# A change to a kernel

A Trainium2 kernel in raw Bass. Each change is traced through the code before it is run; then its result is given, and at the end why.

## The inputs

The reference program's inputs, by name, type and shape:

~~~text
x: float32 [2, 512, 256]
ctx_1024: float32 [2, 1024, 256]
L0_xattn_Wq: float32 [16, 256, 16]
L0_xattn_bq: float32 [16, 16]
L0_xattn_Wk: float32 [16, 256, 16]
L0_xattn_bk: float32 [16, 16]
L0_xattn_Wv: float32 [16, 256, 16]
L0_xattn_bv: float32 [16, 16]
L0_xattn_Wo: float32 [256, 256]
L0_xattn_bo: float32 [256]
L0_ffn_router_w: float32 [8, 256]
L0_ffn_w_fc: float32 [8, 256, 1024]
L0_ffn_b_fc: float32 [8, 1024]
L0_ffn_w_proj: float32 [8, 1024, 256]
L0_ffn_b_proj: float32 [8, 256]
~~~

## The kernel

This version passes the check below. Parts that the changes do not touch are left out, as marked.

~~~python
from contextlib import ExitStack
import numpy as np
import concourse.bass as bass
from concourse import mybir
# ... lines 5 to 10 stand in the diff
P = 128
BANK = 512
EPS = 1e-5
PART_PAIRS = [(0, 0), (0, 1), (0, 2), (1, 0), (1, 1), (2, 0)]
class Lane:
    def __init__(self, sem):
        self.sem = sem
        self.count = 0
        self.program = []
        self.passed = {}
    def do(self, fn):
        self.program.append(fn)
    def done(self, fn):
        self.count += 1
        self.program.append(lambda e: fn(e).then_inc(self.sem, 1))
        return (self.sem, self.count)
    def dma(self, fn, sem):
        sem.count += 16
        self.program.append(lambda e: fn(e).then_inc(sem.sem, 16))
        return (sem.sem, sem.count)
    def wait(self, *tokens):
        for sem, value in tokens:
            if self.passed.get(id(sem), 0) < value:
                self.passed[id(sem)] = value
                self.program.append(lambda e, s=sem, v=value: e.wait_ge(s, v))
    def step(self, fn):
        token = self.done(fn)
        self.wait(token)
        return token
    def emit(self, engine):
        for fn in self.program:
            fn(engine)
class DmaCount:
# ... lines 44 to 56 stand in the diff
    ST = S // P
    KT = TB // P
    HG = 4
    NG = H // HG
    HPM = P // D
    NPART = 3
# ... lines 63 to 68 stand in the diff
            return ctx.enter_context(nc.sbuf_tensor(name, shape, dt))
# ... lines 70 to 76 stand in the diff
        prob = ctx_p[:, :].rearrange("p (r h s) -> p r h s", r=2, h=HG)
        wq_sb, wk_sb, wv_sb, wo_sb = (sb(n, [P, EC, E]) for n in ("wq_sb", "wk_sb", "wv_sb", "wo_sb"))
        bq_sb, bk_sb = sb("bq_sb", [P, EC]), sb("bk_sb", [P, EC])
        bv_sb, bo_sb = sb("bv_sb", [P, E]), sb("bo_sb", [P, E])
        k_stack = sb("k_stack", [P, B, H, TB], BF16)
        q_stack = sb("q_stack", [P, H, N], BF16)
        v_ones = sb("v_ones", [P, TT, H, 2 * D])
        parts = sb("parts", [P, 2, NPART, 1024], BF16)
        rest = sb("rest", [P, 2, 1024])
        ident = sb("ident", [P, P])
        ident_b = sb("ident_b", [P, P], BF16)
        eps_sb = sb("eps_sb", [P, 1])
        stats = sb("stats", [P, NT, 6])
        mv = sb("mv", [P, NT, 2])
        rstd = sb("rstd", [P, NT])
# ... lines 92 to 118 stand in the diff
        pe, dve, act, pool, sp = (Lane(sem("s_" + n)) for n in ("pe", "dve", "act", "pool", "sp"))
# ... lines 120 to 125 stand in the diff
            return w.rearrange("(c p) n -> p c n", p=P)
        got_wk = [sp.dma(lambda e: e.dma_start(wk_sb[:, :, :], w2(wk)), d_wk),
                  sp.dma(lambda e: e.dma_start(bk_sb[:, :], bk), d_wk)][-1]
        got_ctx = [sp.dma(lambda e: e.dma_start(ctxT[:, :, 0:TB], cv[:, :, 0:TB]), d_ctx[0])]
        got_x = act.dma(lambda e: e.dma_start(x_sb[:, :, :], x.rearrange("(i p) e -> p i e", p=P)), d_x)
        got_wq = [act.dma(lambda e: e.dma_start(wq_sb[:, :, :], w2(wq)), d_wq),
                  act.dma(lambda e: e.dma_start(bq_sb[:, :], bq), d_wq)][-1]
        got_ctx.append(sp.dma(lambda e: e.dma_start(ctxT[:, :, TB:T], cv[:, :, TB:T]), d_ctx[1]))
# ... lines 134 to 141 stand in the diff
            pool.step(lambda e, m=m: e.memset(m[:, :], 0.0))
            made_ident = pool.step(lambda e, m=m: e.affine_select(
                out=m[:, :], in_=m[:, :], compare_op=ALU.not_equal, fill=1.0, base=0,
                pattern=[[-1, P]], channel_multiplier=1))
        pair_of_ones = float(np.array([0x3F803F80], np.uint32).view(np.float32)[0])
        made_key_ones = pool.step(lambda e: e.memset(
# ... lines 148 to 154 stand in the diff
                dve.step(lambda e, i=i: e.bn_stats(stats[:, i, :], src[:, i, :]))
                last = dve.done(lambda e, i=i: e.bn_aggr(mv[:, i, :], stats[:, i, :]))
            act.wait(last, made_ident)
            std = act.done(lambda e: e.activation(rstd[:, :], mv[:, :, 1], ACT.Sqrt, bias=eps_sb[:, :]))
# ... lines 159 to 165 stand in the diff
            made = []
            for n in range(N // BANK):
                for c in range(EC):
                    bank = banks[(n * EC + c) % len(banks)]
                    pe.wait(*free.get(bank, []), made_ident)
                    for j in range(BANK // P):
                        i = n * (BANK // P) + j
                        pe.wait(ready[i])
                        last = pe.done(lambda e, bank=bank, j=j, i=i, c=c: e.transpose(
                            ps[:, bank, j * P:(j + 1) * P], src[:, i, c * P:(c + 1) * P], ident[:, :]))
                    eng = act if c else dve
                    eng.wait(last)
                    if c:
                        t = act.done(lambda e, bank=bank, n=n, c=c: e.activation(
                            dst[:, c, n * BANK:(n + 1) * BANK], ps[:, bank, :], ACT.Copy))
                    else:
                        t = dve.done(lambda e, bank=bank, n=n, c=c: e.tensor_copy(
                            dst[:, c, n * BANK:(n + 1) * BANK], ps[:, bank, :]))
                    free[bank] = [t]
                    made.append(t)
            return made
        free = {}
        d_parts = [dsem("d_parts0"), dsem("d_parts1")]
        d_stack = [dsem(f"d_stack{n}") for n in range(EC * (B + 1))]
        part_rows = [nc.dram_tensor(f"part_rows{n}", [NPART, P, 1024], BF16, kind="Internal").ap()
                     for n in range(EC * (B + 1))]
        parts_read = [None, None]
        blocks = 0
        def project(w, bias, src, cols, m, ready, stack):
            nonlocal blocks
            r = blocks % 2
            b0 = 2 * r
            blocks += 1
            pe.wait(*ready, *free.get(b0, []), *free.get(b0 + 1, []))
            for n in range(2):
                for c in range(EC):
                    last = pe.done(lambda e, n=n, c=c: e.matmul(
                        ps[:, b0 + n, :], w[:, c, m * P:(m + 1) * P],
                        src[:, c, cols + n * BANK:cols + (n + 1) * BANK], start=c == 0, stop=c == EC - 1))
            block = ps[:, b0:b0 + 2, :].rearrange("p a b -> p (a b)")
            act.wait(last)
            if parts_read[r]:
                act.wait(parts_read[r])
            p1 = act.done(lambda e: e.activation(parts[:, r, 0, :], block, ACT.Identity, bias=bias[:, m:m + 1]))
            dve.wait(p1)
            left = dve.step(lambda e: e.scalar_tensor_tensor(
                rest[:, r, :], block, bias[:, m:m + 1], parts[:, r, 0, :], ALU.add, ALU.subtract))
            free[b0] = free[b0 + 1] = [left]
            act.wait(left)
            p2 = act.done(lambda e: e.activation(parts[:, r, 1, :], rest[:, r, :], ACT.Copy))
            dve.wait(p2)
            p3 = dve.done(lambda e: e.tensor_tensor(
                parts[:, r, 2, :], rest[:, r, :], parts[:, r, 1, :], ALU.subtract))
            sp.wait(p1, p2, p3)
            slot = blocks - 1
            kept = sp.dma(lambda e: e.dma_start(
                part_rows[slot].rearrange("a (d h) t -> (d h) a t", d=D), parts[:, r, :, :]), d_parts[r])
            parts_read[r] = kept
            sp.wait(kept)
            return stack(part_rows[slot].rearrange("a (d h) t -> (a d) h t", d=D), m)
        k_ready, q_ready = {}, {}
        def fill(dst, src, rows, first, m):
            n = src.shape[0] if rows is None else rows.stop - rows.start
            return sp.dma(lambda e: e.dma_start(
                dst[first:first + n, m * HPM:(m + 1) * HPM, :], src if rows is None else src[rows]), d_stack[blocks - 1])
        def stack_keys(b):
            return lambda src, m: [fill(k_stack[:, b, :, :], src, slice(0, D * n), D * first, m)
                                   for first, n in ((0, 3), (3, 2), (5, 1))][-1]
        def stack_queries(src, m):
            return [fill(q_stack, src, slice(D * part, D * (part + 1)), D * g, m)
                    for g, (part, _) in enumerate(PART_PAIRS)][-1]
        def k_block(b, m):
            k_ready[b, m] = project(wk_sb, bk_sb, ctxT, b * TB, m, [got_wk, got_ctx[b]], stack_keys(b))
        def q_block(m):
            q_ready[m] = project(wq_sb, bq_sb, xT, 0, m, [got_wq] + xT_made, stack_queries)
        act.wait(got_wk)
        k_block(0, 0)
        xT_made = transpose_rows(xn, xT, normed, [4, 5, 6, 7], free)
        act.wait(got_wq)
        q_block(0)
# ... lines 246 to 250 left out
        for t in range(TT):
            bank = 6 + t % 2
            pe.wait(*free.get(bank, []))
            for c in range(EC):
                last = pe.done(lambda e, t=t, c=c, bank=bank: e.matmul(
                    ps[:, bank, 0:E], ctxT[:, c, t * P:(t + 1) * P], wv_sb[:, c, :], start=c == 0, stop=c == EC - 1))
            act.wait(last)
            v_made = act.done(lambda e, t=t, bank=bank: e.activation(
                v_ones[:, t, :, 0:D], ps[:, bank, 0:E].rearrange("p (h d) -> p h d", h=H), ACT.Copy))
            free[bank] = [v_made]
        groups = B * NG
        units = [(g, hh, i, n) for g in range(groups) for hh in range(HG) for i in range(ST) for n in range(TB // BANK)]
        per_group = len(units) // groups
        per_step = per_group // KT
        LEAD = per_group + per_group // 2
        emitted = 0
        max_read = [free.get(MAX_BANKS, []), free.get(MAX_BANKS + 1, [])]
        neg_made, negT_ready = {}, {}
        d_neg = [dsem("d_neg0"), dsem("d_neg1")]
        misc_read = free.get(MISC, [])
        def heads(g):
            return [HG * (g % NG) + hh for hh in range(HG)]
        def max_unit():
            nonlocal emitted
            g, hh, i, n = units[emitted]
            b, h = g // NG, heads(g)[hh]
            s = emitted % 2
            bank = MAX_BANKS + s
            pe.wait(k_ready[b, h // HPM], q_ready[h // HPM], *max_read[s])
            q0 = b * S + i * P
            made = pe.done(lambda e: e.matmul(ps[:, bank, :], q_stack[0:STACK, h, q0:q0 + P],
                                              k_stack[0:STACK, b, h, n * BANK:(n + 1) * BANK], start=True, stop=True))
            dve.wait(made)
            t = dve.done(lambda e: e.tensor_reduce(mx_half[:, g % 2, hh * ST + i, n:n + 1], ps[:, bank, :],
                                                   AX_X, ALU.max))
            max_read[s] = [t]
            emitted += 1
            if emitted % per_group == 0:
                negate(g, t)
        def negate(g, last_max):
            r = g % 2
            nf = neg_f[:, r, :]
            dve.wait(last_max)
            dve.step(lambda e: e.tensor_reduce(nf, mx_half[:, r, :, :], AX_X, ALU.max, negate=True))
            if g >= 1:
                dve.wait(neg_transposed[g - 1])
            for part in range(NPART):
                view = neg_p[:, :, part, :].rearrange("p i h -> p h i")
                src = nf.rearrange("p (h i) -> p h i", h=HG)
                t = dve.step(lambda e, v=view, s=src: e.tensor_copy(v, s))
                if part < NPART - 1:
                    dve.step(lambda e, v=view, s=src: e.tensor_tensor(s, s, v, ALU.subtract))
            neg_made[g] = t
        neg_transposed = {}
        def spread_max(g):
            nonlocal misc_read
            r = g % 2
            bankT = ps[0:NPART * HG, MISC, 0:S // 2].bitcast(BF16)
            pe.wait(neg_made[g], made_ident, *misc_read)
            for i in range(ST):
                t = pe.done(lambda e, i=i: e.transpose(
                    bankT[:, i * P:(i + 1) * P], neg_p[:, i, :, :].rearrange("p a h -> p (a h)"), ident_b[:, :]))
            neg_transposed[g] = t
            act.wait(t)
            if g >= 2:
                act.wait(negT_ready[g - 2])
            moved = act.done(lambda e: e.activation(negT[:, r, :], bankT, ACT.Copy))
            misc_read = [moved]
            sp.wait(moved)
            b = g // NG
            for hh, h in enumerate(heads(g)):
                negT_ready[g] = sp.dma(lambda e, hh=hh, h=h: e.dma_start(
                    q_stack[STACK:STACK + NPART, h, b * S:(b + 1) * S], negT[hh:NPART * HG:HG, r, :]), d_neg[r])
        exp_done = {}
        pv_done = {}
        st_read = [free.get(0, []) + free.get(1, []), free.get(2, []) + free.get(3, [])]
        def score_pair(g, j, u):
            b = g // NG
            step = g * KT + j
            pe.wait(made_key_ones, negT_ready[g], *st_read[u])
            for a in range(2):
                h = heads(g)[2 * u + a]
                made = pe.done(lambda e, a=a, h=h: e.matmul(
                    ps[:, ST_BANKS + 2 * u + a, :], k_stack[0:STACK + NPART, b, h, j * P:(j + 1) * P],
                    q_stack[0:STACK + NPART, h, b * S:(b + 1) * S], start=True, stop=True))
            act.wait(made)
            if step >= 2:
                act.wait(pv_done[step - 2])
            t = act.done(lambda e: e.activation(
                prob[:, step % 2, 2 * u:2 * u + 2, :], ps[:, ST_BANKS + 2 * u:ST_BANKS + 2 * u + 2, :],
                ACT.Exp, scale=float(SCALE)))
            st_read[u] = [t]
            exp_done[step, u] = t
        o_read = free.get(O_BANK, [])
        def weighted_values(step):
            nonlocal o_read
            g, j = step // KT, step % KT
            b = g // NG
            pe.wait(v_made, made_v_ones, exp_done[step, 0], exp_done[step, 1])
            if j == 0:
                pe.wait(*o_read)
            for hh, h in enumerate(heads(g)):
                t = pe.done(lambda e, hh=hh, h=h: e.matmul(
                    ps[2 * D * hh:2 * D * (hh + 1), O_BANK, :], v_ones[:, b * KT + j, h, :],
                    prob[:, step % 2, hh, :], start=j == 0, stop=j == KT - 1))
            pv_done[step] = t
            if j == KT - 1:
# ... lines 358 to 364 stand in the diff
            nonlocal misc_read
            b = g // NG
            pe.wait(o_moved[g], *misc_read)
            for i in range(ST):
                t = pe.done(lambda e, i=i: e.transpose(
                    ps[:, MISC, i * P:(i + 1) * P], oT[:, i * P:(i + 1) * P], ident[:, :]))
            oT_read[g] = t
            rows = ps[:, MISC, :].rearrange("p (i h d) -> p i h d", i=ST, h=HG)
            h0 = HG * (g % NG) * D
            dst = xn[:, b * ST:(b + 1) * ST, h0:h0 + HG * D].rearrange("p i (h d) -> p i h d", h=HG)
            rs = rsum[:, :].rearrange("p (i h) -> p i h", i=ST)
            dve.wait(t)
            dve.step(lambda e: e.reciprocal(rs, rows[:, :, :, D]))
            for i in range(ST):
                a = dve.done(lambda e, i=i: e.tensor_tensor(
                    dst[:, i, :, :], rows[:, i, :, 0:D],
                    rs[:, i, :].unsqueeze(2).to_broadcast([P, HG, D]), ALU.mult))
            attn_made[g] = a
            misc_read = [a]
        for _ in range(LEAD):
            max_unit()
            if emitted == per_group + 4:
                spread_max(0)
        for step in range(groups * KT):
            g, j = step // KT, step % KT
            score_pair(g, j, 0)
            for k in range(per_step):
                if k == per_step // 2:
                    score_pair(g, j, 1)
                if emitted < len(units):
                    max_unit()
            if step >= 1:
                weighted_values(step - 1)
            if j == 2 and g >= 1:
                normalise(g - 1)
            if j == 5 and g + 1 < groups:
# ... lines 401 to 412 stand in the diff
        attnT_made = transpose_rows(xn, xT, attn_bv, [0, 1, 2, 3], free)
        x1_made = []
        for i in range(NT):
            bank = 4 + i % 4
            pe.wait(*free[bank], *attnT_made)
            for c in range(EC):
                last = pe.done(lambda e, i=i, c=c, bank=bank: e.matmul(
                    ps[:, bank, 0:E], xT[:, c, i * P:(i + 1) * P], wo_sb[:, c, :], start=c == 0, stop=c == EC - 1))
            dve.wait(last, x_bo)
            t = dve.done(lambda e, i=i, bank=bank: e.tensor_tensor(
                x_sb[:, i, :], ps[:, bank, 0:E], x_sb[:, i, :], ALU.add))
            free[bank] = [t]
            x1_made.append(t)
        h2_made = layernorm(x_sb, [[t] for t in x1_made])
        h2T_made = transpose_rows(xn, xT, h2_made, [0, 1, 2, 3], free)
        pe.wait(*h2T_made, *free[4], got_misc)
        for i in range(NT):
            for c in range(EC):
                last = pe.done(lambda e, i=i, c=c: e.matmul(
                    ps[:, 4, i * NE:(i + 1) * NE], xT[:, c, i * P:(i + 1) * P], router_sb[:, c, :],
                    start=c == 0, stop=c == EC - 1))
        lg = ps[:, 4, 0:NT * NE].rearrange("p (i e) -> p i e", i=NT)
        def over_experts(t):
            return t.unsqueeze(2).to_broadcast([P, NT, NE])
        dve.wait(last, made_consts)
        dve.step(lambda e: e.tensor_reduce(red[:, :], lg, AX_X, ALU.max))
        t = dve.step(lambda e: e.tensor_tensor(logit[:, :, :], lg, over_experts(red[:, :]), ALU.subtract))
        free[4] = [t]
        act.wait(t)
        t = act.done(lambda e: e.activation(gate[:, :, :], logit[:, :, :], ACT.Exp))
        dve.wait(t)
        dve.step(lambda e: e.tensor_reduce(red[:, :], gate[:, :, :], AX_X, ALU.add))
        dve.step(lambda e: e.reciprocal(red[:, :], red[:, :]))
        dve.step(lambda e: e.tensor_tensor(gate[:, :, :], gate[:, :, :], over_experts(red[:, :]), ALU.mult))
        for i in range(NT):
            dve.step(lambda e, i=i: e.max(top8[:, i, :], gate[:, i, :]))
            dve.step(lambda e, i=i: e.max_index(idx8[:, i, :], top8[:, i, :], gate[:, i, :]))
        dve.step(lambda e: e.tensor_copy(idxf[:, :, :], idx8[:, :, 0:2]))
        dve.step(lambda e: e.tensor_tensor(red[:, :], top8[:, :, 0], top8[:, :, 1], ALU.add))
        dve.step(lambda e: e.reciprocal(red[:, :], red[:, :]))
        dve.step(lambda e: e.tensor_tensor(top8[:, :, 0:2], top8[:, :, 0:2],
                                           red[:, :].unsqueeze(2).to_broadcast([P, NT, 2]), ALU.mult))
# ... lines 455 to 469 stand in the diff
            free[bank] = [t]
            pe.wait(t)
        y_made = [None] * NT
        for i in range(NT):
            bank = 4 + i % 4
            pe.wait(*free[bank])
            last = pe.done(lambda e, i=i, bank=bank: e.matmul(
                ps[:, bank, 0:E], combT[:, i * P:(i + 1) * P], b_pr_sb[:, :], start=True, stop=True))
            dve.wait(last)
# ... lines 479 to 531 stand in the diff
        block.scalar(lambda e: act.emit(e))
        block.vector(lambda e: dve.emit(e))
        block.tensor(lambda e: pe.emit(e))
def kernel(x, ctx_1024, L0_xattn_Wq, L0_xattn_bq, L0_xattn_Wk, L0_xattn_bk, L0_xattn_Wv, L0_xattn_bv,
           L0_xattn_Wo, L0_xattn_bo, L0_ffn_router_w, L0_ffn_w_fc, L0_ffn_b_fc, L0_ffn_w_proj, L0_ffn_b_proj):
    import concourse.bacc as bacc
    from concourse.bass_utils import run_bass_kernel_spmd
    def columns(w):
# ... lines 540 to 546 stand in the diff
    arrays = {
        "x": x.reshape(-1, x.shape[-1]),
        "ctx_t": np.asarray(ctx_1024).reshape(-1, x.shape[-1]).T,
        "wq": by_dim(L0_xattn_Wq).reshape(x.shape[-1], -1), "bq": by_dim(L0_xattn_bq).reshape(2, P).T,
        "wk": by_dim(L0_xattn_Wk).reshape(x.shape[-1], -1), "bk": by_dim(L0_xattn_bk).reshape(2, P).T,
# ... lines 552 to 565 stand in the diff
~~~

## The check

Each version is built for the chip and then run in the instruction-level simulator with its race detector on. The run must end, and the outputs must be finite and agree with the reference within bounds. A version can fail by a data race, a semaphore race, a deadlock, NaN or inf, wrong values, a read of memory that it has not written, or a refusal by the build. The simulator fills memory that was never written with NaN and refuses most reads of bytes that still belong to an earlier tile.

## Change 1, to the kernel above

~~~diff
--- before.py
+++ after.py
@@ -5,6 +5,7 @@
 F32 = mybir.dt.float32
 BF16 = mybir.dt.bfloat16
 U32 = mybir.dt.uint32
+I32 = mybir.dt.int32
 ALU = mybir.AluOpType
 ACT = mybir.ActivationFunctionType
 AX_X = mybir.AxisListType.X
@@ -44,13 +45,13 @@
     def __init__(self, sem):
         self.sem = sem
         self.count = 0
-def xattn_moe_block(nc, x, ctx_t, wq, bq, wk, bk, wv, bv, wo, bo, router_t, w_fc, b_fc, w_proj, b_proj, out):
+def xattn_moe_block(nc, x, ctx_t, wq, bq, wk, bk, wv, bv, wo, bo, router_t, w1, w_proj, b_proj, out):
     N, E = x.shape
     T = ctx_t.shape[1]
     B = 2
     S, TB = N // B, T // B
     H, D = 16, 16
-    NE, _, HID = w_fc.shape
+    NE, HID, _ = w_proj.shape
     EC = E // P
     NT = N // P
     TT = T // P
@@ -63,6 +64,10 @@
     STACK = D * len(PART_PAIRS)
     HC = HID // P
     SCALE = 1.0 / np.sqrt(D)
+    TOKEN = E + NE
+    ROW = TOKEN + 8
+    TOP = 2
+    SLOTS = TOP * N // P + NE - 1
     ctx = ExitStack()
     with ctx:
         def sb(name, shape, dt=F32):
@@ -70,7 +75,7 @@
         def sem(name):
             return ctx.enter_context(nc.semaphore(name))
         x_sb = sb("x_sb", [P, NT, E])
-        xn = sb("xn", [P, NT, E])
+        xn = sb("xn", [P, NT, ROW])
         xT = sb("xT", [P, EC, N])
         ctx_p = sb("ctx_p", [P, EC * T])
         ctxT = ctx_p[:, :].rearrange("p (c t) -> p c t", c=EC)
@@ -92,27 +97,70 @@
         mx_half = sb("mx_half", [P, 2, HG * ST, 2])
         neg_f = sb("neg_f", [P, 2, HG * ST])
         neg_p = sb("neg_p", [P, ST, NPART, HG], BF16)
-        negT = sb("negT", [NPART * HG, 2, S], BF16)
-        oT = sb("oT", [P, S])
+        negT = rest[0:NPART * HG, 1, S:2 * S].bitcast(BF16).rearrange("p (r s) -> p r s", r=2)
+        oT = rest[:, 1, 0:S]
         rsum = sb("rsum", [P, ST * HG])
-        k0 = k_stack[:, 0, :, :].rearrange("p h t -> p (h t)").bitcast(F32)
-        half = EC * HID
-        w_fc_sb = [k0[:, r * 2 * half:r * 2 * half + half].rearrange("p (c h) -> p c h", c=EC) for r in range(2)]
-        w_pr_sb = [k0[:, r * 2 * half + half:(r + 1) * 2 * half].rearrange("p (c n) -> p c n", c=HC) for r in range(2)]
+        keys = k_stack[:, :, :, :].rearrange("p b h t -> p (b h t)").bitcast(F32)
+        w_pr_sb = keys[:, 0:NE * HC * E]
+        W1 = EC * HID + HC
         vflat = v_ones[:, :, :, :].rearrange("p t h d -> p (t h d)")
-        hidT = [vflat[:, r * HC * S:(r + 1) * HC * S].rearrange("p (c s) -> p c s", c=HC) for r in range(2)]
-        b_fc_sb = sb("b_fc_sb", [P, NE, HC])
+        W1_BUFS = vflat.shape[1] // W1
+        w1_sb = [vflat[:, r * W1:(r + 1) * W1] for r in range(W1_BUFS)]
+        qflat = q_stack[:, :, :].rearrange("p h t -> p (h t)").bitcast(F32)
+        X_BUFS = 3
+        sizes = [ROW] * X_BUFS + [E] * 2 + [HC * P] * 2 + [E] * 2
+        starts = [sum(sizes[:n]) for n in range(len(sizes))]
+        assert starts[-1] + sizes[-1] <= qflat.shape[1]
+        pieces = [qflat[:, a:a + n] for a, n in zip(starts, sizes)]
+        row_sb, pieces = pieces[:X_BUFS], pieces[X_BUFS:]
+        rowT = [v.rearrange("p (c t) -> p c t", c=EC) for v in pieces[0:2]]
+        hidT = [v.rearrange("p (c t) -> p c t", c=HC) for v in pieces[2:4]]
+        y_sb = pieces[4:6]
         b_pr_sb = sb("b_pr_sb", [NE, E])
+        spare = parts[:, :, :, :].rearrange("p r a t -> p (r a t)").bitcast(F32)
+        used = 0
+        def late(shape, dt=F32):
+            nonlocal used
+            n = int(np.prod(shape[1:]))
+            view = spare[:, used:used + n]
+            used += n
+            view = view if dt == F32 else view.bitcast(dt)
+            axes = "abcd"[:len(shape) - 1]
+            return view.rearrange(f"p ({' '.join(axes)}) -> p {' '.join(axes)}", **dict(zip(axes, shape[1:])))
         router_sb = sb("router_sb", [P, EC, NE])
-        logit = sb("logit", [P, NT, NE])
-        gate = sb("gate", [P, NT, NE])
-        red = sb("red", [P, NT])
-        top8 = sb("top8", [P, NT, 8])
-        idx8 = sb("idx8", [P, NT, 8], U32)
-        idxf = sb("idxf", [P, NT, 2])
+        logit = late([P, NT, NE])
+        gate = late([P, NT, NE])
+        red = late([P, NT])
+        top8 = late([P, NT, 8])
+        idx8 = late([P, NT, 8], U32)
+        idxf = late([P, NT, 2])
         iota_e = sb("iota_e", [P, NE])
-        hot = sb("hot", [P, 2, NT, NE])
-        comb = sb("comb", [P, NT, NE])
+        hot = late([P, 2, NT, NE])
+        chosen = late([P, NT, NE])
+        before = late([P, NT, NE])
+        place = late([P, NT, NE])
+        picked = late([P, NT, NE])
+        slot_f = late([P, TOP, NT])
+        slot = late([P, TOP, NT], U32)
+        count = late([P, NE])
+        multiples = sb("multiples", [P, NE, NT])
+        over = late([P, NE, NT])
+        tiles = late([P, NE])
+        ends = late([P, NE])
+        upto = sb("upto", [P, NE, NE])
+        upto_t = late([P, NE, NE])
+        number = sb("number", [P, SLOTS, NE])
+        passed = late([P, SLOTS, NE + 1])
+        mine = late([P, SLOTS, NE])
+        expert_f = late([P, SLOTS])
+        expert = late([P, SLOTS], I32)
+        earlier = sb("earlier", [P, P])
+        ones = sb("ones", [P, P])
+        blank = sb("blank", [P, ROW])
+        token_i = sb("token_i", [P, NT + 1], I32)
+        wt = sb("wt", [P, 2, NE])
+        weight = sb("weight", [P, 2])
+        token_u = sb("token_u", [P, X_BUFS], U32)
         combT = rest[0:NE, 0, :]
         ps = ctx.enter_context(nc.psum_tensor("ps", [P, 8, BANK], F32))
         ST_BANKS, MAX_BANKS, O_BANK, MISC = 0, 4, 6, 7
@@ -120,6 +168,9 @@
         def dsem(name):
             return DmaCount(sem(name))
         d_x, d_wk, d_wq, d_wv, d_misc, d_out = (dsem(n) for n in ("d_x", "d_wk", "d_wq", "d_wv", "d_misc", "d_out"))
+        d_blank, d_pr, d_sent, d_y0, d_add = (dsem(n) for n in ("d_blank", "d_pr", "d_sent", "d_y0", "d_add"))
+        d_w1 = [dsem(f"d_w1_{r}") for r in range(W1_BUFS)]
+        d_row = [dsem(f"d_row{r}") for r in range(X_BUFS)]
         d_ctx = [dsem(f"d_ctx{b}") for b in range(B)]
         cv = ctx_t.rearrange("(c p) t -> p c t", p=P)
         def w2(w):
@@ -134,8 +185,7 @@
         got_wv = sp.dma(lambda e: e.dma_start(wv_sb[:, :, :], w2(wv)), d_wv)
         for dst, src in ((wo_sb[:, :, :], w2(wo)),
                          (bv_sb[:, :], bv.partition_broadcast(P)), (bo_sb[:, :], bo.partition_broadcast(P)),
-                         (router_sb[:, :, :], w2(router_t)), (b_pr_sb[:, :], b_proj),
-                         (b_fc_sb[:, :, :], b_fc)):
+                         (router_sb[:, :, :], w2(router_t)), (b_pr_sb[:, :], b_proj)):
             got_misc = sp.dma(lambda e, d=dst, s=src: e.dma_start(d, s), d_misc)
         pool.step(lambda e: e.memset(eps_sb[:, :], EPS))
         for m in (ident, ident_b):
@@ -148,7 +198,25 @@
             k_stack[STACK:STACK + NPART, :, :, :].rearrange("p b h t -> p (b h t)").bitcast(F32), pair_of_ones))
         made_v_ones = pool.step(lambda e: e.memset(v_ones[:, :, :, D:2 * D], 1.0))
         for k in range(NE):
-            made_consts = pool.step(lambda e, k=k: e.memset(iota_e[:, k:k + 1], float(k)))
+            pool.step(lambda e, k=k: e.memset(iota_e[:, k:k + 1], float(k)))
+        for k in range(NT):
+            pool.step(lambda e, k=k: e.memset(multiples[:, :, k:k + 1], float(P * k)))
+        for j in range(SLOTS):
+            pool.step(lambda e, j=j: e.memset(number[:, j, :], float(j)))
+        for m in (upto, earlier, ones):
+            pool.step(lambda e, m=m: e.memset(m[:], 1.0))
+        pool.step(lambda e: e.affine_select(out=upto[:, :, :], in_=upto[:, :, :], compare_op=ALU.is_ge, fill=0.0,
+                                            base=0, pattern=[[1, NE], [-1, NE]], channel_multiplier=0))
+        pool.step(lambda e: e.affine_select(out=earlier[:, :], in_=earlier[:, :], compare_op=ALU.is_ge, fill=0.0,
+                                            base=-1, pattern=[[1, P]], channel_multiplier=-1))
+        pool.step(lambda e: e.memset(blank[:, :], 0.0))
+        pool.step(lambda e: e.iota(token_i[:, :], pattern=[[P, NT + 1]], base=0, channel_multiplier=1))
+        made_consts = pool.step(lambda e: e.tensor_copy(blank[:, TOKEN:TOKEN + 1], token_i[:, NT:NT + 1]))
+        rows_dram = nc.dram_tensor("rows_dram", [SLOTS * P, ROW], F32, kind="Internal").ap()
+        pool.wait(made_consts)
+        blanked = pool.dma(lambda e: e.dma_start(
+            rows_dram.rearrange("(j p) n -> p j n", p=P),
+            blank[:, :].unsqueeze(1).to_broadcast([P, SLOTS, ROW])), d_blank)
         def layernorm(src, ready):
             for i in range(NT):
                 dve.wait(*ready[i])
@@ -159,7 +227,7 @@
             dve.wait(std)
             dve.step(lambda e: e.reciprocal(rstd[:, :], rstd[:, :]))
             return [dve.done(lambda e, i=i: e.tensor_scalar(
-                xn[:, i, :], src[:, i, :], mv[:, i, 0:1], rstd[:, i:i + 1], ALU.subtract, ALU.mult))
+                xn[:, i, 0:E], src[:, i, :], mv[:, i, 0:1], rstd[:, i:i + 1], ALU.subtract, ALU.mult))
                 for i in range(NT)]
         normed = layernorm(x_sb, [[got_x]] * NT)
         def transpose_rows(src, dst, ready, banks, free):
@@ -358,7 +426,7 @@
                 act.wait(t)
                 if g >= 1:
                     act.wait(oT_read[g - 1])
-                o_moved[g] = act.done(lambda e: e.activation(oT[:, :], ps[:, O_BANK, :], ACT.Copy))
+                o_moved[g] = act.done(lambda e: e.activation(oT, ps[:, O_BANK, :], ACT.Copy))
                 o_read = [o_moved[g]]
         oT_read, o_moved, attn_made = {}, {}, {}
         def normalise(g):
@@ -401,12 +469,18 @@
                 spread_max(g + 1)
         weighted_values(groups * KT - 1)
         normalise(groups - 1)
+        pr = w_proj.rearrange("x (c p) n -> x p c n", p=P)
+        for b in range(B):
+            sp.wait(pv_done[(b + 1) * NG * KT - 1])
+            for x_ in range(b * NE // B, (b + 1) * NE // B):
+                w_pr_got = sp.dma(lambda e, x_=x_: e.dma_start(
+                    w_pr_sb[:, x_ * HC * E:(x_ + 1) * HC * E].rearrange("p (c n) -> p c n", c=HC), pr[x_]), d_pr)
         pool.wait(got_misc, got_x, normed[-1])
         x_bo = None
         for i in range(NT):
             x_bo = pool.step(lambda e, i=i: e.tensor_tensor(x_sb[:, i, :], x_sb[:, i, :], bo_sb[:, :], ALU.add))
         dve.wait(attn_made[groups - 1], got_misc)
-        attn_bv = [dve.done(lambda e, i=i: e.tensor_tensor(xn[:, i, :], xn[:, i, :], bv_sb[:, :], ALU.add))
+        attn_bv = [dve.done(lambda e, i=i: e.tensor_tensor(xn[:, i, 0:E], xn[:, i, 0:E], bv_sb[:, :], ALU.add))
                    for i in range(NT)]
         free = {ST_BANKS: st_read[0], ST_BANKS + 1: st_read[0], ST_BANKS + 2: st_read[1], ST_BANKS + 3: st_read[1],
                 MAX_BANKS: max_read[0], MAX_BANKS + 1: max_read[1], O_BANK: o_read, MISC: misc_read}
@@ -455,15 +529,59 @@
         for a in range(2):
             dve.step(lambda e, a=a: e.tensor_tensor(hot[:, a, :, :], iota_e[:, :].unsqueeze(1).to_broadcast([P, NT, NE]),
                                                     over_experts(idxf[:, :, a]), ALU.is_equal))
+        chose = dve.step(lambda e: e.tensor_tensor(chosen[:, :, :], hot[:, 0, :, :], hot[:, 1, :, :], ALU.add))
+        pe.wait(chose, made_consts, *free[7])
+        flat = chosen[:, :, :].rearrange("p i e -> p (i e)")
+        pe.done(lambda e: e.matmul(ps[:, 7, 0:NT * NE], earlier[:, :], flat, start=True, stop=True))
+        ranked = pe.done(lambda e: e.matmul(ps[:, 7, NT * NE:2 * NT * NE], ones[:, :], flat, start=True, stop=True))
+        rank = ps[:, 7, 0:NT * NE].rearrange("p (i e) -> p i e", i=NT)
+        total = ps[:, 7, NT * NE:2 * NT * NE].rearrange("p (i e) -> p i e", i=NT)
+        dve.wait(ranked)
+        dve.step(lambda e: e.memset(before[:, 0, :], 0.0))
+        dve.step(lambda e: e.memset(passed[:, :, 0:1], 1.0))
+        for i in range(1, NT):
+            dve.step(lambda e, i=i: e.tensor_tensor(before[:, i, :], before[:, i - 1, :], total[:, i - 1, :], ALU.add))
+        dve.step(lambda e: e.tensor_tensor(count[:, :], before[:, NT - 1, :], total[:, NT - 1, :], ALU.add))
+        dve.step(lambda e: e.tensor_tensor(over[:, :, :], count[:, :].unsqueeze(2).to_broadcast([P, NE, NT]),
+                                           multiples[:, :, :], ALU.is_gt))
+        dve.step(lambda e: e.tensor_reduce(tiles[:, :], over[:, :, :], AX_X, ALU.add))
+        dve.step(lambda e: e.tensor_tensor(upto_t[:, :, :], upto[:, :, :],
+                                           tiles[:, :].unsqueeze(1).to_broadcast([P, NE, NE]), ALU.mult))
+        dve.step(lambda e: e.tensor_reduce(ends[:, :], upto_t[:, :, :], AX_X, ALU.add))
+        dve.step(lambda e: e.tensor_tensor(passed[:, :, 1:NE + 1], number[:, :, :],
+                                           ends[:, :].unsqueeze(1).to_broadcast([P, SLOTS, NE]), ALU.is_ge))
+        dve.step(lambda e: e.tensor_reduce(expert_f[:, :], passed[:, :, 1:NE + 1], AX_X, ALU.add))
+        expert_known = dve.step(lambda e: e.tensor_scalar(
+            expert[:, :], expert_f[:, :], float(NE - 1), None, ALU.min))
+        dve.step(lambda e: e.tensor_tensor(count[:, :], ends[:, :], tiles[:, :], ALU.subtract))
+        dve.step(lambda e: e.tensor_scalar(count[:, :], count[:, :], float(P), None, ALU.mult))
+        dve.step(lambda e: e.tensor_tensor(place[:, :, :], before[:, :, :], rank, ALU.add))
+        dve.step(lambda e: e.tensor_tensor(place[:, :, :], place[:, :, :],
+                                           count[:, :].unsqueeze(1).to_broadcast([P, NT, NE]), ALU.add))
+        for a in range(TOP):
+            dve.step(lambda e, a=a: e.tensor_tensor(picked[:, :, :], place[:, :, :], hot[:, a, :, :], ALU.mult))
+            t = dve.step(lambda e, a=a: e.tensor_reduce(slot_f[:, a, :], picked[:, :, :], AX_X, ALU.add))
+        slots_known = dve.step(lambda e: e.tensor_copy(slot[:, :, :], slot_f[:, :, :]))
+        free[7] = [slots_known]
+        for a in range(TOP):
             dve.step(lambda e, a=a: e.tensor_tensor(hot[:, a, :, :], hot[:, a, :, :],
                                                     over_experts(top8[:, :, a]), ALU.mult))
-        comb_made = dve.step(lambda e: e.tensor_tensor(comb[:, :, :], hot[:, 0, :, :], hot[:, 1, :, :], ALU.add))
+        dve.step(lambda e: e.tensor_tensor(xn[:, :, E:TOKEN], hot[:, 0, :, :], hot[:, 1, :, :], ALU.add))
+        dve.step(lambda e: e.memset(xn[:, :, TOKEN + 1:ROW], 0.0))
+        comb_made = dve.step(lambda e: e.tensor_copy(xn[:, :, TOKEN:TOKEN + 1], token_i[:, 0:NT].unsqueeze(2)))
+        dve.done(lambda e: e.tensor_tensor(mine[:, :, :], passed[:, :, 0:NE], passed[:, :, 1:NE + 1], ALU.subtract))
+        pool.wait(comb_made, slots_known, blanked)
+        for i in range(NT):
+            for a in range(TOP):
+                sent = pool.dma(lambda e, i=i, a=a: e.indirect_dma_start(
+                    out=rows_dram, out_offset=bass.IndirectOffsetOnAxis(ap=slot[:, a, i:i + 1], axis=0),
+                    in_=xn[:, i, :], in_offset=None), d_sent)
         for n in range(2):
             bank = 5 + n
             pe.wait(comb_made, *free[bank])
             for j in range(4):
                 last = pe.done(lambda e, j=j, n=n, bank=bank: e.transpose(
-                    ps[0:NE, bank, j * P:(j + 1) * P], comb[:, 4 * n + j, :], ident[:, :]))
+                    ps[0:NE, bank, j * P:(j + 1) * P], xn[:, 4 * n + j, E:TOKEN], ident[:, :]))
             act.wait(last)
             t = act.done(lambda e, n=n, bank=bank: e.activation(
                 combT[:, n * BANK:(n + 1) * BANK], ps[0:NE, bank, :], ACT.Copy))
@@ -479,53 +597,104 @@
             y_made[i] = dve.done(lambda e, i=i, bank=bank: e.tensor_tensor(
                 x_sb[:, i, :], ps[:, bank, 0:E], x_sb[:, i, :], ALU.add))
             free[bank] = [y_made[i]]
-        d_w = [dsem("d_w0"), dsem("d_w1")]
-        w_used = {}
-        k0_free = pv_done[NG * KT - 1]
-        hid_read = {0: pv_done[groups * KT - 1], 1: pv_done[groups * KT - 1]}
-        turn = 0
-        for x_ in range(NE):
-            r = x_ % 2
-            if x_ >= 2:
-                sp.wait(w_used[x_ - 2])
-            else:
-                sp.wait(k0_free)
-            sp.dma(lambda e, x_=x_, r=r: e.dma_start(w_fc_sb[r], w_fc[x_].rearrange("(c p) h -> p c h", p=P)), d_w[r])
-            w_got = sp.dma(lambda e, x_=x_, r=r: e.dma_start(
-                w_pr_sb[r], w_proj[x_].rearrange("(c p) n -> p c n", p=P)), d_w[r])
-            for n in range(N // BANK):
-                hb = turn % 2
-                turn += 1
-                for c2 in range(HC):
-                    bank = c2 % 4
-                    pe.wait(w_got, *free[bank])
+        y_rows = out.rearrange("(i p) e -> i p e", p=P)
+        sp.wait(*y_made)
+        for i in range(NT):
+            y_kept = sp.dma(lambda e, i=i: e.dma_start(y_rows[i], x_sb[:, i, :]), d_y0)
+        y_kept = sp.dma(lambda e: e.dma_start(y_rows[NT], blank[:, 0:E]), d_y0)
+        w1_used, rows_used, row_turned, hid_used, y_sent = {}, {}, {}, {}, {}
+        w1_got, row_got = {}, {}
+        q_free = pv_done[groups * KT - 1]
+        attention_free = [q_free, exp_done[groups * KT - 1, 1]]
+        def fetch(j):
+            r, x_ = j % W1_BUFS, j % X_BUFS
+            if j == 0:
+                sp.wait(expert_known, *attention_free)
+            if j >= W1_BUFS:
+                sp.wait(w1_used[j - W1_BUFS])
+            def first_layer(e):
+                which = e.value_load(expert[0:1, j:j + 1], min_val=0, max_val=NE - 1)
+                return e.dma_start(w1_sb[r], w1[bass.ds(which, 1), :, :].rearrange("a p n -> p (a n)"))
+            w1_got[j] = sp.dma(first_layer, d_w1[r])
+            sp.wait(sent)
+            if j >= X_BUFS:
+                sp.wait(*rows_used[j - X_BUFS])
+            row_got[j] = sp.dma(lambda e: e.dma_start(row_sb[x_], rows_dram[j * P:(j + 1) * P, :]), d_row[x_])
+        def hidden(j):
+            r, x_, a = j % W1_BUFS, j % X_BUFS, j % 2
+            tb = 6 + a
+            pe.wait(row_got[j], *free[tb])
+            for c in range(EC):
+                t = pe.done(lambda e, c=c: e.transpose(
+                    ps[:, tb, c * P:(c + 1) * P], row_sb[x_][:, c * P:(c + 1) * P], ident[:, :]))
+            dve.wait(t)
+            if j >= 2:
+                dve.wait(w1_used[j - 2])
+            turned = dve.done(lambda e: e.tensor_copy(
+                rowT[a], ps[:, tb, 0:E].rearrange("p (c t) -> p c t", c=EC)))
+            free[tb] = [turned]
+            dve.wait(row_got[j])
+            dve.step(lambda e: e.tensor_tensor(wt[:, a, :], row_sb[x_][:, E:TOKEN], mine[:, j, :], ALU.mult))
+            weighed = dve.step(lambda e: e.tensor_reduce(weight[:, a:a + 1], wt[:, a, :], AX_X, ALU.add))
+            if j >= X_BUFS:
+                dve.wait(y_sent[j - X_BUFS])
+            numbered = dve.done(lambda e: e.tensor_copy(token_u[:, x_:x_ + 1], row_sb[x_][:, TOKEN:TOKEN + 1]))
+            rows_used[j] = [t, numbered]
+            pe.wait(turned, w1_got[j])
+            w1v = w1_sb[r][:, 0:EC * HID].rearrange("p (c h) -> p c h", c=EC)
+            if j >= 2:
+                act.wait(hid_used[j - 2])
+            for n in range(2):
+                bank = 2 * a + n
+                pe.wait(*free[bank])
+                for q in range(HC // 2):
+                    c2 = n * (HC // 2) + q
                     for c in range(EC):
-                        last = pe.done(lambda e, r=r, c=c, c2=c2, n=n, bank=bank: e.matmul(
-                            ps[:, bank, :], w_fc_sb[r][:, c, c2 * P:(c2 + 1) * P],
-                            xT[:, c, n * BANK:(n + 1) * BANK], start=c == 0, stop=c == EC - 1))
-                    act.wait(last, hid_read[hb])
-                    t = act.done(lambda e, x_=x_, c2=c2, hb=hb, bank=bank: e.activation(
-                        hidT[hb][:, c2, :], ps[:, bank, :], ACT.Gelu_apprx_tanh, bias=b_fc_sb[:, x_, c2:c2 + 1]))
-                    free[bank] = [t]
-                hid_made = t
-                for j in range(BANK // P):
-                    i = n * (BANK // P) + j
-                    bank = 4 + j
-                    pe.wait(hid_made, *free[bank])
-                    for c2 in range(HC):
-                        last = pe.done(lambda e, r=r, c2=c2, j=j, hb=hb, bank=bank: e.matmul(
-                            ps[:, bank, 0:E], hidT[hb][:, c2, j * P:(j + 1) * P], w_pr_sb[r][:, c2, :],
-                            start=c2 == 0, stop=c2 == HC - 1))
-                    dve.wait(last, y_made[i])
-                    y_made[i] = dve.done(lambda e, i=i, x_=x_, bank=bank: e.scalar_tensor_tensor(
-                        x_sb[:, i, :], ps[:, bank, 0:E], comb[:, i, x_:x_ + 1], x_sb[:, i, :], ALU.mult, ALU.add))
-                    free[bank] = [y_made[i]]
-                hid_read[hb] = last
-            w_used[x_] = last
-        for i in range(NT):
-            sp.wait(y_made[i])
-            all_out = sp.dma(lambda e, i=i: e.dma_start(out[i * P:(i + 1) * P, :], x_sb[:, i, :]), d_out)
-        sp.wait(all_out)
+                        last = pe.done(lambda e, q=q, c2=c2, c=c, bank=bank: e.matmul(
+                            ps[:, bank, q * P:(q + 1) * P], w1v[:, c, c2 * P:(c2 + 1) * P], rowT[a][:, c, :],
+                            start=c == 0, stop=c == EC - 1))
+                act.wait(last)
+                for q in range(HC // 2):
+                    c2 = n * (HC // 2) + q
+                    t = act.done(lambda e, q=q, c2=c2, bank=bank: e.activation(
+                        hidT[a][:, c2, :], ps[:, bank, q * P:(q + 1) * P], ACT.Gelu_apprx_tanh,
+                        bias=w1_sb[r][:, EC * HID + c2:EC * HID + c2 + 1]))
+                free[bank] = [t]
+            w1_used[j] = t
+            return t
+        def second_layer(j, made):
+            a = j % 2
+            bank = 4 + a
+            pe.wait(made, w_pr_got, *free[bank])
+            here = {}
+            pe.do(lambda e: here.update(which=e.value_load(expert[0:1, j:j + 1], min_val=0, max_val=NE - 1)))
+            for c2 in range(HC):
+                last = pe.done(lambda e, c2=c2: e.matmul(
+                    ps[:, bank, 0:E], hidT[a][:, c2, :],
+                    w_pr_sb[:, bass.ds(here["which"] * (HC * E) + c2 * E, E)], start=c2 == 0, stop=c2 == HC - 1))
+            hid_used[j] = last
+            dve.wait(last)
+            if j >= 2:
+                dve.wait(y_sent[j - 2])
+            scaled = dve.done(lambda e: e.tensor_scalar(
+                y_sb[a], ps[:, bank, 0:E], weight[:, a:a + 1], None, ALU.mult))
+            free[bank] = [scaled]
+            pool.wait(scaled, y_kept)
+            if j >= 1:
+                pool.wait(y_sent[j - 1])
+            y_sent[j] = pool.dma(lambda e: e.indirect_dma_start(
+                out=out, out_offset=bass.IndirectOffsetOnAxis(ap=token_u[:, j % X_BUFS:j % X_BUFS + 1], axis=0),
+                in_=y_sb[a], in_offset=None, compute_op=ALU.add), d_add)
+        hid_made = {}
+        pe.wait(expert_known)
+        for j in range(SLOTS):
+            fetch(j)
+            hid_made[j] = hidden(j)
+            if j >= 1:
+                second_layer(j - 1, hid_made[j - 1])
+        second_layer(SLOTS - 1, hid_made[SLOTS - 1])
+        pool.wait(y_sent[SLOTS - 1])
+        sp.wait(y_kept, y_sent[SLOTS - 1])
         block = ctx.enter_context(nc.Block())
         block.sync(lambda e: sp.emit(e))
         block.gpsimd(lambda e: pool.emit(e))
@@ -540,7 +709,11 @@
         w = np.asarray(w)
         return w.transpose(1, 0, 2).reshape(w.shape[1], -1)
     x = np.asarray(x)
-    b_fc = np.asarray(L0_ffn_b_fc)
+    w_fc, b_fc = np.asarray(L0_ffn_w_fc), np.asarray(L0_ffn_b_fc)
+    n_exp, n_feat, n_hid = w_fc.shape
+    w1 = np.concatenate([
+        w_fc.reshape(n_exp, n_feat // P, P, n_hid).transpose(0, 2, 1, 3).reshape(n_exp, P, -1),
+        b_fc.reshape(n_exp, -1, P).transpose(0, 2, 1)], axis=2)
     def by_dim(w):
         w = np.asarray(w)
         return w.reshape(2, 8, -1, w.shape[-1]).transpose(2, 0, 3, 1)
@@ -552,14 +725,14 @@
         "wv": columns(L0_xattn_Wv), "bv": np.asarray(L0_xattn_bv).reshape(-1),
         "wo": np.asarray(L0_xattn_Wo), "bo": np.asarray(L0_xattn_bo),
         "router_t": np.asarray(L0_ffn_router_w).T,
-        "w_fc": np.asarray(L0_ffn_w_fc),
-        "b_fc": b_fc.reshape(b_fc.shape[0], -1, P).transpose(2, 0, 1),
+        "w1": w1,
         "w_proj": np.asarray(L0_ffn_w_proj), "b_proj": np.asarray(L0_ffn_b_proj),
     }
     arrays = {f"in_{k}": np.ascontiguousarray(v) for k, v in arrays.items()}
     nc = bacc.Bacc("TRN2", target_bir_lowering=False, num_devices=1)
     ins = [nc.dram_tensor(k, v.shape, mybir.dt.from_np(v.dtype), kind="ExternalInput").ap() for k, v in arrays.items()]
-    out = nc.dram_tensor("out_y", arrays["in_x"].shape, F32, kind="ExternalOutput").ap()
+    tokens, features = arrays["in_x"].shape
+    out = nc.dram_tensor("out_y", (tokens + P, features), F32, kind="ExternalOutput").ap()
     xattn_moe_block(nc, *ins, out)
     r = run_bass_kernel_spmd(nc, [arrays], core_ids=[0])
-    return r.results[0]["out_y"].reshape(x.shape)
+    return r.results[0]["out_y"][:tokens].reshape(x.shape)
~~~

### Trace

1. The diff in order.
   - `I32` is added. The signature takes `w1`, and NE and HID come from `w_proj`.
   - `TOKEN`, `ROW`, `TOP` and `SLOTS` are new. `xn` widens to ROW.
   - `negT` and `oT` become views of `rest[:, 1, :]`.
   - `w_pr_sb` covers all of `k_stack`, and `w1_sb` covers `v_ones`.
   - Row, hidden and output buffers cover `q_stack`. Router scratch covers `parts`.
   - New semaphores are d_blank, d_pr, d_sent, d_y0, d_add, d_w1 and d_row.
   - Pool builds the constants and blanks `rows_dram`.
   - Projection weights load after attention.
   - Bank 7 gets rank and total, and DVE computes slots. Pool scatters rows.
   - The dense expert loop becomes 23 dispatched tiles that accumulate into `out`, which grows by P rows.

2. Sizes. The 1024-wide `parts` and the group arithmetic give N=1024, S=512, TB=1024, T=2048, NT=8 and E=256. The old weight views fit HID=1024 and HC=8; NE=8 then fills `keys` exactly: 8·8·256 = 16384 fp32, against 2·16·1024/2 = 16384. `vflat` has 8192 and W1 = 2056, so W1_BUFS = 3 (6168 used). `qflat` has 8192; the pieces take 3·272 + 512 + 2048 + 512 = 3888. `parts` gives 3072 fp32; the late views take about 1300.

3. SBUF total. The passing code is near 207 KiB, so the change is counted in bytes per partition. Removed: negT 2048, oT 2048, b_fc 256, and scratch 1888 or so (logit 256, gate 256, red 32, top8 256, idx8 256, idxf 64, hot 512, comb 256), about 6240. Added: xn 512, multiples 256, upto 256, number 736, earlier 512, ones 512, blank 1088, the small ones about 120, near 3992. The total falls, even with padding on the small tensors.

4. Does a late projection still use `rest[:, 1, :]` when ACT writes `negT` or `oT`? `negT` has 512 fp32 = 1024 bf16 = 2·512, disjoint from `oT` at columns 0:512. The first `negT` write follows `act.wait(t)`. That t is a PE transpose behind `pe.wait(neg_made[g], ...)`, a DVE step counted after the p3 subtractions. The project calls in the omitted lines sit before this code in program order, and p2 is on ACT itself with `dve.wait(p2)` in the chain. `oT` is later still. `combT` uses row 0. This closes.

5. Are `parts` bytes still being read when the router writes them? `kept` is waited on by SP before the stack DMAs. Their tokens are `k_ready` and `q_ready`, which PE waits on in `max_unit`, and DVE waits on PE. The first late write (`red`) is far behind that.

6. `w_pr_sb`. For b=0 SP waits pv_done[31], for b=1 pv_done[63]. These imply the scores of that batch through exp_done, and the max units precede them on PE. Experts 0–3 occupy columns 0:8192, exactly the b=0 half. The w1 and row DMAs wait on pv_done[63] and the last exp. The new names are written before they are read.

7. Constants. `upto[a,b]` keeps a−b≥0, an inclusive prefix. `earlier[p,t]` keeps t−p−1≥0, so `earlier.T @ chosen` counts p<t. `token_i[p,i]` = 128i+p; column 8 gives 1024+p, copied to blank[:,264]. Each Pool op is a step with a wait. `made_consts` now names the last one, and both DVE and PE wait on it.

8. Slot arithmetic. `over` counts k in 0..7 with count > 128k, which is ceil(count/128) up to 1024. The tile sum is at most floor((2048+8·127)/128) = 23 = SLOTS. With counts 300 and 100, tiles are 3, 1 and ends are 3, 4. Tile 0 gives expert 0; tile 3 gives 1. A spare tile gives 8, clamped to 7, while `mine` is all zero there. `count` becomes (ends−tiles)·128 and `place` adds before+rank. Slots are unique. `before[:,0,:]` and `passed[:,:,0:1]` are memset before being read.

9. Bank 7: rank occupies columns 0:64 and total 64:128, two complete start/stop matmuls. The second clears bits and not data, by the Trainium skill's PSUM page. DVE waits `ranked`, and PE returns only after `slots_known`. This holds.

10. `mine` is written with `done` and no own wait. Is its first read, in hidden(0), stale? The y loop at i=4 makes PE wait on y_made[0], a later DVE count, and DVE then waits on PE. The chain covers it.

11. Scatter. Pool waits comb_made, slots_known and blanked. The 16 DMAs share d_sent and only the total 256 is waited on, by SP before any row load. They are not ordered among themselves. Do two touch one row? By step 8 the (token, expert) slots differ and the two experts of a token differ, so the real destinations are disjoint. A checker that took the whole tensor as written would object; the printed code does not show that.

12. Dispatch loop.
    - j=0: SP waits expert_known and the attention tokens, loads w1 buffer 0, waits `sent`, and loads row buffer 0. PE transposes into bank 6; DVE copies rowT, forms the weight and token_u. PE fills banks 0 and 1, and ACT applies gelu after each bank's last matmul.
    - j=3: w1 waits w1_used[0], an ACT token that covers both the matmuls and the bias. The row waits [PE transpose, numbered]. token_u waits y_sent[0], set in trip 1.
    - j=22: rowT waits w1_used[20], hidT waits hid_used[20], set in trip 21. y_sb waits y_sent[20]. Bank 4 waits scaled[20].
    - weight[:,0] is rewritten at j after `dve.step` on wt, whose count is past scaled[j−2].

    No wait names a later producer.

13. PE reads `expert` by value_load after `pe.wait(expert_known)`; `here` is set before the matmul lambdas at emit. The maximum offset is 7·2048+7·256+256 = 16384, within bounds. The w1 slice has a unit first axis and merges to [128,2056].

14. Output. SP writes 8 tiles and blank zeros into rows 1024..1151 after all y_made. Pool waits y_kept, then each accumulate waits y_sent[j−1]. The DMA page of the Trainium skill says duplicate indices in one accumulating DMA lose additions. Within a tile real tokens are distinct, and blanks are 1024+p, distinct by partition. Across tiles the waits serialise. Issuing from GpSimd suits accumulation. Blank rows have zero gates, finite hidden values and contribute 0.

15. Numbers. Rows carry the normalised h2, the same data as before in xT; gates come from xn[:,E:TOKEN], and combT with b_proj is kept. The tail columns are zeroed, so the row DMA reads no unwritten bytes.

16. Weighing. No fault was found. The riskiest new access is the accumulate into `out`, closed by `pool.wait(y_sent[j - 1])` and `pool.wait(scaled, y_kept)`. The residual doubt is the set of mutually unordered scatters to `rows_dram`, disjoint by value only, and the register-driven operand on PE. The forecast is a pass.

Verdict before the run: it passes the check (chance of passing: 77 in 100).

### Result

The version passed the check.

## Why change 1 passed

A near version failed with a data race:

~~~text
PsumBankConflict: PSUM bank conflict (core 0): Activation READ(ps) and the earlier PE WRITE(ps) both use PSUM bank 0, partitions 0-31, and nothing orders them: the earlier instruction is PE instruction #996 and engine Activation is only synchronized with PE instructions through #990.
Prior Instruction I-4373 :  PE Matmult out=[dt.float32@ps_set+384:[[4096, 128], [1, 128]]] in=[dt.float32@q_stack_set+944:[[8192, 128], [1, 128]], dt.float32@v_ones_set+1408:[[8192, 128], [1, 128]]] start_tensor_calc=False stop_tensor_calc=True tile_size=(128, 128) tile_position=(0, 0)  update:S[s_pe]++1
[cut]
~~~

From that version to this one:

~~~diff
--- before.py
+++ after.py
@@ -654,5 +654,7 @@
                             ps[:, bank, q * P:(q + 1) * P], w1v[:, c, c2 * P:(c2 + 1) * P], rowT[a][:, c, :],
                             start=c == 0, stop=c == EC - 1))
-                    act.wait(last)
+                act.wait(last)
+                for q in range(HC // 2):
+                    c2 = n * (HC // 2) + q
                     t = act.done(lambda e, q=q, c2=c2, bank=bank: e.activation(
                         hidT[a][:, c2, :], ps[:, bank, q * P:(q + 1) * P], ACT.Gelu_apprx_tanh,
~~~

The place that could most easily have broken is the packing of four hidden chunks into one PSUM bank. The old loop used `bank = c2 % 4`, a whole bank for each chunk. The new one writes `ps[:, bank, q * P:(q + 1) * P]` for q = 0..3, two matmuls each, so eight PE writes share a bank.

In the near version `act.wait(last)` stood inside that q loop. The first gelu then waited only for the q=0 pair. The message fits: Activation is synchronized through PE #990 while the conflicting write is #996. Its output `ps_set+384` is q=3, and `v_ones_set+1408` is 1·1024 + 3·128, so c=1, c2=3: the eighth matmul of bank 0. The columns read and written were disjoint, and the pair still conflicted.

Here `act.wait(last)` follows the whole q loop, so ACT starts on a bank only after its eighth matmul. In the other direction, `free[bank] = [t]` with `pe.wait(*free[bank])` holds PE until the last gelu of that bank is done. Banks 0 and 1 alternate with 2 and 3 by `2 * a + n`.

The deciding rule is in the message and in the Trainium skill's PSUM page: two engines must be ordered by bank and quadrant, not by address.

On a chip. No chip run of this version is shown, and a pass in the simulator leaves that open.

The trace in hindsight. The forecast was right. Step 12 holds the line that decided it: "ACT applies gelu after each bank's last matmul". It did not ask what a wait per chunk would do in a shared bank, and step 16 named the accumulate into `out` as riskiest instead. The sizes recount: 3888, 6168, 16384, 23 slots, and 6240 bytes removed against 3992 added. Step 4 rested on left-out lines for the remaining projections. The pass settles the doubts of steps 11 and 16 for the simulator only: the unordered scatters and the register-driven PE operand were accepted.

To carry over. When a change packs several matmul outputs that used to have a bank each into one PSUM bank, check that the reading engine waits for the last PE write to that bank, even where the columns are disjoint, and that PE waits for the last read before it writes there again.
